# A change to a kernel

A Trainium2 kernel in Tile. Each change is traced through the code before it is run; then its result is given, and at the end why.

## The inputs

From the reference program:

~~~python
kernel_name = 'mk_xattn_ffn_d2_seqx_r4_1a9d7b'
~~~

The reference program's inputs, by name, type and shape:

~~~text
x: float32 [4, 512, 512]
ctx_1024: float32 [4, 512, 256]
L0_xattn_in_proj_w: float32 [512, 256]
L0_xattn_conv_w: float32 [512, 4]
L0_xattn_conv_b: float32 [512]
L0_xattn_x_proj_w: float32 [48, 512]
L0_xattn_dt_proj_w: float32 [512, 16]
L0_xattn_dt_proj_b: float32 [512]
L0_xattn_A_log: float32 [512, 16]
L0_xattn_D: float32 [512]
L0_ffn_gate_weight: float32 [64, 512]
L0_ffn_gate_up_proj: float32 [64, 384, 512]
L0_ffn_down_proj: float32 [64, 512, 192]
L0_ffn_similarity: float32 [64, 64]
L1_xattn_Wq: float32 [512, 2048]
L1_xattn_Wk: float32 [256, 2048]
L1_xattn_Wv: float32 [256, 2048]
L1_xattn_Wo: float32 [2048, 512]
L1_xattn_gq: float32 [128]
L1_xattn_gk: float32 [128]
L1_ffn_w1: float32 [2048, 512]
L1_ffn_w2: float32 [512, 2048]
~~~

## The kernel

This version passes the check below. Parts that the changes do not touch are left out, as marked.

~~~python
from contextlib import ExitStack
import concourse.bass as bass
import concourse.tile as tile
from concourse import mybir
from concourse._compat import with_exitstack
from concourse.masks import make_identity
F32 = mybir.dt.float32
F16 = mybir.dt.float16
BF16 = mybir.dt.bfloat16
I16 = mybir.dt.int16
I32 = mybir.dt.int32
U32 = mybir.dt.uint32
AF = mybir.ActivationFunctionType
ALU = mybir.AluOpType
AX = mybir.AxisListType
PSUM = bass.MemoryType.PSUM
DRAM = bass.MemoryType.DRAM
P = 128
B, S, DM = 4, 512, 512
NT = B * S // P
NC = DM // P
CTX = 256
EPS = 1e-5
DS, DC, DR = 16, 4, 16
NG = 4
# ... lines 26 to 37 stand in the diff
DH = 2048
RESET = 1e30
MAGIC = 12582912.0
class Common:
    def __init__(self, tc, pool):
        nc = tc.nc
        self.tc, self.nc, self.pool = tc, nc, pool
        self.ident = pool.tile([P, P], F32, name="ident")
        make_identity(nc, self.ident)
        self.ones = pool.tile([P, P], F32, name="ones")
        nc.vector.memset(self.ones, 1.0)
        self.half = pool.tile([P, 1], F32, name="mhalf")
        nc.vector.memset(self.half, -0.5)
    def gains(self, w):
        nc, pool = self.nc, self.pool
        g = pool.tile([HD, 2], F32, name="gains")
        nc.scalar.dma_start(g[:, 0:1], w["gq"])
        nc.scalar.dma_start(g[:, 1:2], w["gk"])
        self.gkq = pool.tile([HD, 1], F32, name="gkq")
        nc.gpsimd.tensor_tensor(self.gkq, g[:, 0:1], g[:, 1:2], ALU.mult)
        nc.gpsimd.tensor_scalar(self.gkq, self.gkq, HD ** -0.5, None, ALU.mult)
def rsqrt(nc, pool, out, v, tag):
    shape = list(out.shape)
    r = pool.tile(shape, F32, name=f"rs_r_{tag}", tag=f"rs_r_{tag}")
    t = pool.tile(shape, F32, name=f"rs_t_{tag}", tag=f"rs_t_{tag}")
    nc.scalar.activation(t, v, AF.Sqrt)
    nc.vector.reciprocal(r, t)
    nc.vector.tensor_tensor(t, r, r, ALU.mult)
    nc.vector.tensor_tensor(t, t, v, ALU.mult)
    nc.vector.tensor_scalar(t, t, -0.5, 1.5, ALU.mult, ALU.add)
    nc.vector.tensor_tensor(out, r, t, ALU.mult)
def layernorm_stats(nc, pool, xs, tag):
    n = len(xs)
    mv = pool.tile([P, n, 2], F32, name=f"mv_{tag}", tag=f"mv_{tag}")
    for i, x in enumerate(xs):
        st = pool.tile([P, 6], F32, name=f"st_{tag}", tag=f"st_{tag}")
        nc.vector.bn_stats(st, x)
        nc.vector.bn_aggr(mv[:, i, :], st)
    ve = pool.tile([P, n], F32, name=f"ve_{tag}", tag=f"ve_{tag}")
    nc.vector.tensor_scalar(ve, mv[:, :, 1], EPS, None, ALU.add)
    rstd = pool.tile([P, n], F32, name=f"rstd_{tag}", tag=f"rstd_{tag}")
    rsqrt(nc, pool, rstd, ve, tag)
    return mv, rstd
class Plan:
    def __init__(self):
        self.steps, self.count, self.now = [], 0, 0
    def at(self, time, f, *a):
        self.steps.append((time, self.count, f, a))
        self.count += 1
    def run(self):
        while self.steps:
            step = min(self.steps, key=lambda x: x[:2])
            self.steps.remove(step)
            self.now, _, f, a = step
            f(*a)
class Gate:
    W = E + SEL
    def __init__(self, cm, x_all, w, dr, const, work, row, psum):
        self.cm, self.x_all, self.dr = cm, x_all, dr
        self.work, self.row, self.psum = work, row, psum
        nc = self.nc = cm.nc
        self.gwT = const.tile([P, NC, E], F32, name="gwT")
        nc.sync.dma_start(self.gwT, w["gate_wT"].rearrange("(c p) e -> p c e", p=P))
        self.four = const.tile([P, TOPK], F32, name="four")
        nc.vector.memset(self.four, 2.0)
        self.s = {}
    def stats(self, t):
        nc = self.nc
        sts = self.work.tile([P, 6], F32, name="g_st")
        nc.vector.bn_stats(sts, self.x_all[:, t, :])
        mv = self.work.tile([P, 2], F32, name="g_mv")
        nc.vector.bn_aggr(mv, sts)
        ve = self.work.tile([P, 1], F32, name="g_ve")
        nc.gpsimd.tensor_scalar(ve, mv[:, 1:2], EPS, None, ALU.add)
        rstd = self.work.tile([P, 1], F32, name="g_rstd")
        nc.gpsimd.tensor_tensor(rstd, ve, self.cm.half, ALU.pow)
        self.s[t] = mv, rstd
    def norm(self, t):
        nc = self.nc
        mv, rstd = self.s[t]
# ... lines 118 to 125 left out
    def logits(self, t):
        nc = self.nc
        xT = self.row("xT").rearrange("p (c t) -> p c t", c=NC)
        nc.scalar.copy(xT, self.s[t])
# ... lines 130 to 132 left out
    def exps(self, t):
# ... lines 134 to 137 left out
        z = self.s[t] = self.work.tile([P, 3, self.W], F32, name="g_z")
        nc.gpsimd.memset(z[:, 0, E:], 2.0)
        nc.scalar.activation(z[:, 0, 0:E], pl, AF.Exp, bias=nmx)
    def top(self, t):
        nc = self.nc
        z = self.s.pop(t)
        top = self.work.tile([P, TOPK], F32, name="g_top")
# ... lines 145 to 153 left out
def ssm_phase(ctx, cm, x_all, w, kv, dr):
    tc, nc = cm.tc, cm.nc
    pool = {n: ctx.enter_context(tc.tile_pool(name=f"a_p{n}", bufs=n)) for n in (1, 2, 3, 4, 5, 6)}
    cp = ctx.enter_context(tc.tile_pool(name="a_const", bufs=1))
# ... lines 158 to 160 left out
    py = ctx.enter_context(tc.tile_pool(name="a_py", bufs=1, space=PSUM))
# ... lines 162 to 168 left out
    winT = pool[4].tile([P, KC, DM], F32, name="winT", tag="bb")
# ... lines 170 to 178 left out
    for at, rows_ in ((slice(0, DR), slice(0, DR)), (slice(R // 2, R), slice(DR, DR + 2 * DS))):
        nc.scalar.dma_start(xpT[:, :, at],
                            w["x_proj_wT"][:, rows_].rearrange("(c p) k -> p c k", p=P))
    dtT = cp.tile([DR + 1, DM], F32, name="dtT")
# ... lines 183 to 186 left out
    half = cp.tile([P, NC], F32, name="half")
    nc.vector.memset(half, -0.5)
    cm.gains(w)
    bc_dram = dp.tile([B, R // 2, S], F32, name="bc_dram")
    wcv_dram = dp.tile([P, KC, DC, DM], F32, name="wcv_dram")
# ... lines 192 to 202 left out
    def load_wcv(b, c):
        t = pool[2].tile([P, KC, DC, P], F32, name="wcvc")
        nc.sync.dma_start(t, wcv_dram[:, :, :, c * P:(c + 1) * P])
        st[b]["w"].append(t)
    def conv(b, c, parts):
        s = st[b]
        if 0 in parts:
            s["pin"] = ps.tile([P, S], F32, name="pin")
        for i in parts:
# ... lines 212 to 214 left out
    def take_conv(b, c):
        u = pool[6].tile([P, S], F32, name="u")
        nc.scalar.activation(u, st[b]["pin"], AF.Identity, bias=vecs["conv_b"][:, c:c + 1])
        st[b]["u"].append(u)
    def conv_0(c):
# ... lines 220 to 226 left out
        nc.scalar.copy(xin[:, DC - 1:], pin)
# ... lines 228 to 234 left out
        s["u"].append(u)
    def fold():
        cw = pool[4].tile([P, DC, DM], F32, name="cw", tag="cb")
        nc.sync.dma_start(cw, w["conv_wT"].unsqueeze(0).to_broadcast([P, DC, DM]))
        for k, tag in enumerate(("bb", "cb")):
            t = pool[4].tile([P, DC, DM], F32, name=f"wcv{k}", tag=tag)
            nc.gpsimd.tensor_tensor(t, winT[:, k:k + 1, :].to_broadcast([P, DC, DM]), cw,
# ... lines 242 to 250 left out
    def norm(b):
# ... lines 252 to 255 left out
        nc.gpsimd.tensor_tensor(s["rstd"], ve, half, ALU.pow)
# ... lines 257 to 259 left out
    def silu_gz(b):
        s = st[b]
        for c in range(NC):
# ... lines 263 to 265 left out
            s["gz"].append(gz)
# ... lines 267 to 274 left out
    def rows(b, g):
        for name, row in (("bb", g * NG), ("cb", DS + g * NG)):
# ... lines 277 to 279 left out
            st[b][name].append(t)
# ... lines 281 to 295 left out
    def steps_b(b, c):
# ... lines 297 to 305 left out
        s["delta"].append(delta)
        s["du"].append(du)
    VT = H // HG * (S // P)
    pvs, wvs = {}, {}
    def load_wv(n):
        g = n // (S // P) % (H // HG)
        cols = slice(g * HG * HD, (g + 1) * HG * HD)
        wvs[n // (S // P)] = t = pool[2].tile([P, KC, HG * HD], F32, name="Wv")
        nc.sync.dma_start(t, w["Wv"][:, cols].rearrange("(k p) e -> p k e", p=P))
    def values(b, n, Wv):
        g, kc = divmod(n, S // P)
        pv = pvs[b, n] = ps.tile([P, HG * HD], F32, name="pv")
        at = slice(DC - 1 + kc * P, DC - 1 + (kc + 1) * P)
# ... lines 319 to 321 left out
    def take_values(b, n):
        g, kc = divmod(n, S // P)
        v = pool[1].tile([P, HG * HD], F32, name="v")
        nc.scalar.copy(v, pvs.pop((b, n)))
        nc.sync.dma_start(kv["v"][b, g, :, kc, :], v)
    seq = [(b, c, i) for b in range(B) for c in range(NC) for i in range(NP)]
# ... lines 328 to 354 left out
    def turn_onto(yT, t, first, last):
        for lc in range(NC):
            nc.tensor.matmul(yT[:, lc, :], t[:, lc * P:(lc + 1) * P], cm.ident,
                             is_transpose=True, start=first and lc == 0, stop=last,
                             skip_group_check=True)
# ... lines 360 to 379 left out
    def take_gate(b, c):
        s = st[b]
        s["gzT"] = pool[1].tile([P, NC, P], F32, name="gzT")
        nc.scalar.copy(s["gzT"], s["pgz"])
# ... lines 384 to 388 left out
    def ahead(b, s):
# ... lines 390 to 412 left out
        if s == 20 and b + 1 < B:
            start(b + 1)
        if s == 20 and b + 1 == B:
            load_ctx(0, again=True)
        if s in (26, 28, 30, 31):
            rows(b, (26, 28, 30, 31).index(s))
# ... lines 419 to 424 left out
    def key_steps(b, s, ends):
        if 1 <= b < B - 1:
            for j, at in enumerate((3, 6, 11, 14)):
# ... lines 428 to 437 left out
        if b == B - 2 and ends and s in (18, 22):
            h = s - 18
            keys.load(h, h + HG, pool[2], "wcvc")
        if b == B - 1:
# ... lines 442 to 465 left out
    for g in range(DS // NG):
        rows(0, g)
    for b in range(1, B):
# ... lines 469 to 481 left out
    for q, (b, c, i) in enumerate(seq):
# ... lines 483 to 501 left out
        if b + 1 < B:
# ... lines 503 to 507 left out
        if q % 2:
            values((b + 1) % B, q % SL // 2, wvs[q // 8])
        elif q > 0:
            take_values(*last)
        last = (b + 1) % B, q % SL // 2
# ... lines 513 to 519 left out
    result(B - 1, NC - 1)
# ... lines 521 to 523 left out
def moe_phase(ctx, cm, x_all, w, kv, dr, out):
    tc, nc = cm.tc, cm.nc
    keep = ctx.enter_context(tc.tile_pool(name="b_keep", bufs=1))
    dp = ctx.enter_context(tc.tile_pool(name="b_dram", bufs=1, space=DRAM))
    y_dram = dp.tile([ROWS[E], DM], F32, name="y_dram")
    z_dram = dp.tile([NOV * P, DM], F32, name="z_dram")
    r = dict(wk=keep.tile([P, NT, TOPK], F32, name="wk"),
             pos=keep.tile([P, NT, TOPK], I32, name="pos"),
# ... lines 532 to 534 left out
             room=keep.tile([E, 1], F32, name="room"),
             many=keep.tile([1, 1], I32, name="many"))
    tern = Ternary(cm, keep, w)
    with ExitStack() as es:
        more = es.enter_context(tc.tile_pool(name="b_more", bufs=1))
# ... lines 540 to 545 left out
        many = nc.values_load(r["many"][0:1, 0:1], min_val=0, max_val=NOV)
        with tc.If(many > 0):
            rest(cm, x_all, w, dr["xn"], z_dram, r, many)
    with tc.manual_schedule():
        attend(cm, x_all, w, kv, y_dram, r["wk"], r["pos"], tern, out)
@with_exitstack
def combine(ctx, cm, x_all, y_dram, wk, pos):
    gp = ctx.enter_context(cm.tc.tile_pool(name="b_comb", bufs=8))
    for t in range(NT):
        for k in range(TOPK):
            combine_slot(cm, gp, x_all, y_dram, wk, pos, t, k)
def combine_slot(cm, pool, x_all, y_dram, wk, pos, t, k):
    nc = cm.nc
    yg = gather(nc, pool, "yg", DM, y_dram[:, :], pos[:, t, k:k + 1])
# ... lines 560 to 562 left out
def route(ctx, cm, x_all, w, kv, dr, r, more, keys, ex):
    tc, nc = cm.tc, cm.nc
    cp = ctx.enter_context(tc.tile_pool(name="r_const", bufs=1))
# ... lines 566 to 568 left out
    vec, gp, act, pe = nc.vector, nc.gpsimd, nc.scalar, nc.tensor
    plan = Plan()
    LOW, SL = 11, TOPK
# ... lines 572 to 575 left out
    def iota(shape, name, pattern, mult=0, dtype=I32):
# ... lines 577 to 579 left out
    def cast(t, name, dtype=F32):
        f = c[name] = cp.tile(list(t.shape), dtype, name=name)
        act.copy(f, t)
# ... lines 583 to 591 left out
    def made(name, shape, pattern, mult=0, dtype=F32):
# ... lines 593 to 599 left out
    def lanes():
        c["lanes"] = cp.tile([E, P], F16, name="lanes")
        act.copy(c["lanes"], c["lane"][0:E, :].to_broadcast([E, P]))
# ... lines 603 to 614 left out
    router = Gate(cm, x_all, w, dr, cp, p2, lambda n: p2.tile([P, DM], F32, name=f"g_{n}"),
# ... lines 616 to 618 left out
    def mask(t):
        z = router.top(t)
        vec.tensor_scalar(m48[:, t], z[:, 1:, 0:E], 0.0, None, ALU.is_lt)
# ... lines 622 to 630 left out
    def take_mask(h):
        act.copy(mT[:, h * HALF:(h + 1) * HALF, :], c["mT", h])
    def mapping():
# ... lines 634 to 657 left out
        vec.tensor_scalar(mapc, prim_c, 0.5, None, ALU.is_lt)
# ... lines 659 to 673 left out
    def ranks(h):
# ... lines 675 to 677 left out
        pe.matmul(pr.rearrange(f), c["onesb"], c["bias"].rearrange(f), start=True, stop=False,
                  skip_group_check=True)
        pe.matmul(pr.rearrange(f), c["before"], ch.rearrange(f), start=False, stop=False,
                  skip_group_check=True)
        for t in range((h + 1) * HALF - 1):
            n = min(HALF, (h + 1) * HALF - 1 - t)
            pe.matmul(pr[:, HALF - n:, :], c["ones"], bmid(chosen[:, t, :], n), start=False,
                      stop=t == (h + 1) * HALF - 2, skip_group_check=True)
    codes = r["codes"] = more.tile([P, NT, E], F32, name="codes")
    top = r["top"] = more.tile([P, NT, TOPK], F32, name="slot_codes")
    def code(h):
        at = slice(h * HALF, (h + 1) * HALF)
# ... lines 690 to 693 left out
    col = cp.tile([P, NT, TOPK], I16, name="slot_col")
    lin = cp.tile([P, NT, TOPK], I16, name="slot_lin")
    def decode(h):
        at = slice(h * HALF, (h + 1) * HALF)
        v = p2.tile([P, HALF, TOPK], I32, name="v")
        vec.tensor_scalar(v, top[:, at, :], -1.0, None, ALU.add)
        for out, op, by in ((col, ALU.arith_shift_right, 7), (lin, ALU.bitwise_and, P - 1)):
            t = p2.tile([P, HALF, TOPK], I32, name="v2")
# ... lines 702 to 723 left out
    def places():
# ... lines 725 to 729 left out
        vec.tensor_scalar(key, cnt, float(E), c["lane"][0:E, :], ALU.mult, ALU.subtract)
        ks = cp.tile([E, E], F32, name="keys")
        vec.scalar_tensor_tensor(ks, c["tot"], float(E), c["e"][0:E, :], ALU.mult, ALU.subtract)
        vec.tensor_scalar(ks, ks, key, None, ALU.is_gt)
        place = r["place"] = more.tile([E, 1], F32, name="place")
        vec.tensor_reduce(place, ks, AX.X, ALU.add)
        c["at"] = cp.tile([E, E], F16, name="at")
        vec.tensor_scalar(c["at"], c["e"][0:E, :], place, None, ALU.is_equal)
    def weight_rows():
        pp = small_psum([P, E])
        pe.matmul(pp, c["lanes"], c["at"], start=True, stop=True)
        rows = cp.tile([P, E], F32, name="rows")
        vec.tensor_scalar(rows, pp, float(P), c["lane"], ALU.mult, ALU.add)
        vec.tensor_copy(r["widx"], rows)
    def to_places():
        ls = cp.tile([P, 3, E], F16, name="ls")
        act.copy(ls, c["list"].rearrange("p (a e) -> p a e", a=3))
# ... lines 747 to 750 left out
        act.copy(lT, pl)
# ... lines 752 to 756 left out
    for t in range(NT):
        for name, d in zip(Gate.STEPS, (0, 2, 2.7, 3.8, 5.5, 7.2)):
# ... lines 759 to 774 left out
    plan.at(U + 5, places)
# ... lines 776 to 783 left out
class Keys:
    KC = CTX // P
    KB = S // P
    def __init__(self, cm, w, kv, small, row, psum, ctx, direct=None):
        self.cm, self.nc, self.w, self.kv = cm, cm.nc, w, kv
        self.small, self.row, self.psum, self.ctx, self.direct = small, row, psum, ctx, direct
        self.wk = {}
        self.pk = self.sq = self.pss = None
    def load(self, h0, h1, pool, tag):
        t = pool.tile([P, self.KC, (h1 - h0) * HD], F32, name="k_w", tag=tag)
        for h in range(h0, h1, HG):
            cols = slice(h * HD, min(h + HG, h1) * HD)
# ... lines 796 to 800 left out
        ctx, at = self.ctx(b)
# ... lines 802 to 812 left out
        self.nc.scalar.activation(sq, pk, AF.Square)
        self.nc.scalar.activation(kT, pk, AF.Copy, scale=self.cm.gkq)
        self.nc.sync.dma_start(self.kv["k"][b, h], kT)
        self.pk, self.sq = None, (b * H + h, sq)
    def squares(self):
        if self.sq is None:
            return
        i, sq = self.sq
        pss = self.psum([P, self.KB], "kpss")
        for j in range(self.KB):
            self.nc.tensor.matmul(pss[:, j:j + 1], sq[:, j * P:(j + 1) * P], self.cm.ones[:, 0:1],
                                  start=True, stop=True)
        self.sq, self.pss = None, (i, pss)
    def take(self):
        if self.pss is None:
            return
        i, pss = self.pss
        if self.direct is None:
            ms = self.small.tile([P, self.KB], F32, name="k_ms")
        else:
            ms, self.direct = self.direct[:, 0:self.KB], self.direct[:, self.KB:]
        self.nc.scalar.activation(ms, pss, AF.Copy, bias=EPS, scale=1.0 / HD)
        if self.direct is None:
            self.nc.sync.dma_start(self.kv["ms"][:, i * self.KB:(i + 1) * self.KB], ms)
        self.pss = None
def gather(nc, pool, name, width, table, index):
    n = index.shape[0]
    t = pool.tile([P, width], F32, name=name)
    nc.gpsimd.indirect_dma_start(out=t[0:n, :], out_offset=None, in_=table,
                                 in_offset=bass.IndirectOffsetOnAxis(ap=index, axis=0))
    return t
class Expert:
    def __init__(self, cm, wp, sp, yp, ps, pg, po, w, xn_dram):
        self.cm, self.nc = cm, cm.nc
        self.wp, self.sp, self.yp, self.ps, self.pg, self.po = wp, sp, yp, ps, pg, po
        self.w, self.xn_dram = w, xn_dram
    def load(self, widx, toks):
        s = {}
        self.load_rows(s, toks)
        self.load_weights(s, widx)
        return s
    def load_rows(self, s, toks):
        s["n"] = [t.shape[0] for t in toks]
        s["xg"] = [gather(self.nc, self.wp, f"xg{min(j, 1)}", DM, self.xn_dram[:, :], t)
                   for j, t in enumerate(toks)]
    def load_weights(self, s, widx):
        nc = self.nc
        s["wg"] = gather(nc, self.wp, "wg", NC * 2 * FI, self.w["gate_up"], widx).rearrange(
            "p (c f) -> p c f", c=NC)
        s["wd"] = gather(nc, self.wp, "wd", 2 * DM, self.w["down"], widx).rearrange(
            "p (j h) -> p j h", j=2)
    def turn_x(self, s, j):
        nc = self.nc
        if j >= len(s["n"]):
            return
        if j == 0:
            s["xT"] = self.sp.tile([P, NC, 3 * P], F32, name="xT")
        n = s["n"][j]
        pt = self.ps.tile([P, NC, P], F32, name="pt")
        for c in range(NC):
            nc.tensor.transpose(pt[:, c, 0:n], s["xg"][j][0:n, c * P:(c + 1) * P],
                                self.cm.ident[0:n, 0:n])
        out = s["xT"][:, :, j * P:j * P + n]
        (nc.vector.tensor_copy if j == 1 else nc.scalar.copy)(out, pt[:, :, 0:n])
    def gate_up(self, s, m):
        nc, n = self.nc, sum(s["n"])
        if m == 0:
            s["pg"] = []
            s["sg"] = self.sp.tile([P, 2, 3 * P], F32, name="sg")
            s["h"] = self.sp.tile([P, 2, 3 * P], F32, name="h")
        pgs, sg, h = s["pg"], s["sg"], s["h"]
        pg = self.pg.tile([P, 3 * P], F32, name="pg")
        for c in range(NC):
            nc.tensor.matmul(pg[:, 0:n], s["wg"][:, c, m * P:(m + 1) * P], s["xT"][:, c, 0:n],
                             start=c == 0, stop=c == NC - 1)
        pgs.append(pg)
        if m == 0:
            nc.scalar.activation(sg[:, 0, 0:n], pg[:, 0:n], AF.Silu)
        elif m == 1:
            nc.scalar.activation(sg[FL:, 1, 0:n], pg[0:FL, 0:n], AF.Silu)
# ... lines 893 to 899 stand in the diff
        pos = []
        for j, n in enumerate(s["n"]):
            po = self.po.tile([P, DM], F32, name="po")
# ... lines 903 to 912 stand in the diff
            nc.sync.dma_start(out, yo[0:n, :])
class Experts:
    def __init__(self, cm, w, dr, y_dram, r, wp):
        self.cm, self.w, self.dr, self.y_dram, self.r, self.wp = cm, w, dr, y_dram, r, wp
        self.st = [{} for _ in range(E)]
        self.ex = Expert(cm, wp, None, None, None, None, None, w, dr["xn"])
    def load_weights(self, i):
        if i < E:
            self.ex.load_weights(self.st[i], self.r["widx"][:, i:i + 1])
    def load_rows(self, i):
        if i < E:
            self.ex.load_rows(self.st[i], [
                self.r["tok"][0:min(P, ROOM[i] - j * P), j, i:i + 1]
                for j in range(BASE[i + 1] - BASE[i])])
    def run(self, tern, more, keys, kv):
        with ExitStack() as es:
            self.run_in(es, tern, more, keys, kv)
    def run_in(self, ctx, tern, more, keys, kv):
        cm, ex, st = self.cm, self.ex, self.st
        tc = cm.tc
        ex.sp = ctx.enter_context(tc.tile_pool(name="e_s", bufs=2))
        ex.yp = ctx.enter_context(tc.tile_pool(name="e_y", bufs=3))
        ex.ps = ctx.enter_context(tc.tile_pool(name="e_ps", bufs=2, space=PSUM))
        ex.pg = ctx.enter_context(tc.tile_pool(name="e_pg", bufs=3, space=PSUM))
        ex.po = ctx.enter_context(tc.tile_pool(name="e_po", bufs=3, space=PSUM))
        tp = ctx.enter_context(tc.tile_pool(name="e_t", bufs=2))
        kp = ctx.enter_context(tc.tile_pool(name="e_k", bufs=1))
        key_list = key_tasks(keys, self.w, kp, ex.ps)
        slots, norms = slot_tasks(cm, self.dr, kv, self.r, more, ex.ps)
        tasks = slots + tern.tasks(tp, ex.ps) + norms
        many = len(tasks)
        done = 0
        self.load_rows(0)
        self.load_rows(1)
        for i in range(E + 2):
            self.load_rows(i + 2)
            self.load_weights(i + 2)
            keys.take()
            for m in range(3):
                if 1 <= i <= E:
                    ex.gate_up(st[i - 1], m)
                if i < E:
                    ex.turn_x(st[i], m)
            if i >= 2 and key_list:
                key_list.pop(0)()
            if i >= 2:
                ends = list(range(ROWS[i - 2], ROWS[i - 1], P)) + [ROWS[i - 1]]
                ex.down(st[i - 2], [self.y_dram[r0:r1, :] for r0, r1 in zip(ends, ends[1:])])
                while tasks and done < (i - 1) * many / E:
                    tasks.pop(0)()
                    done += 1
            keys.squares()
        assert not tasks and not key_list
def key_tasks(keys, w, pool, ps):
    nc = keys.nc
    left = [(1, h) for h in range(H)] + [(b, h) for b in (2, 3) for h in range(HG, 2 * HG)]
    ctx = {}
    keys.row = lambda n: pool.tile([P, S], F32, name=f"k_{n}")
    keys.psum = lambda shape, name: ps.tile(shape, F32, name=name, tag="pt")
    keys.ctx = lambda b: (ctx[b], 0)
    def load(b0, h0, b, h):
        if b != b0:
            t = ctx[b] = pool.tile([P, CTX // P, S], F32, name="k_ctx")
            nc.sync.dma_start(t, w["ctxT"][:, b * S:(b + 1) * S].rearrange("(k p) s -> p k s",
                                                                           p=P))
        if h // HG != h0 // HG:
            keys.load(h // HG * HG, (h // HG + 1) * HG, pool, "k_w")
    def task(n):
        keys.task(*left[n])
        keys.evict()
        if n + 1 < len(left):
            load(*left[n], *left[n + 1])
    load(-1, -1, *left[0])
    return [lambda n=n: task(n) for n in range(len(left))]
def slot_tasks(cm, dr, kv, r, pool, ps):
    nc = cm.nc
    vec, gp, act, pe = nc.vector, nc.gpsimd, nc.scalar, nc.tensor
    c = {}
    codes, chosen = r["codes"], r["chosen"]
    wt = r["weights"] = pool.tile([P, NT, E], F32, name="wt")
# ... lines 993 to 1018 stand in the diff
        vec.tensor_copy(e, i)
        c["limit"] = pool.tile([E, 1], F32, name="s_limit")
        vec.tensor_tensor(c["limit"], room, e, ALU.add)
        vec.tensor_tensor(first, first, e, ALU.subtract)
    def many():
        pp = ps.tile([1, 1], F32, name="pmany", tag="pt")
        pe.matmul(pp, r["nov"], cm.ones[0:E, 0:1], start=True, stop=True)
        vec.tensor_copy(r["many"], pp)
    def row(name):
        d = pool.tile([E, E], F32, name="s_diag")
        vec.tensor_scalar(d, cm.ident[0:E, 0:E], c[name], None, ALU.mult)
        pp = ps.tile([P, E], F32, name="prow", tag="pt")
        pe.matmul(pp, cm.ones[0:E, :], d, start=True, stop=True)
        c[name] = pool.tile([P, E], F32, name=f"s_{name}_row")
        vec.tensor_copy(c[name], pp)
    def load():
        nc.sync.dma_start(wt, dr["z"][:, :, 0, 0:E].rearrange("t p e -> p t e"))
    def weigh(n):
        if n == 0:
            vec.tensor_tensor(wt, wt, r["m48"][:, :, 0, :], ALU.mult)
        elif n == 1:
            s = pool.tile([P, NT], F32, name="s_sum")
            vec.tensor_reduce(s, wt, AX.X, ALU.add)
            vec.tensor_scalar(s, s, 1e-12, None, ALU.max)
            vec.reciprocal(s, s)
            vec.tensor_tensor(wt, wt, s.unsqueeze(2).to_broadcast([P, NT, E]), ALU.mult)
    def remap(q):
        at = slice(q * NC, (q + 1) * NC)
        pt = ps.tile([E, NC, P], F32, name="pwT", tag="pt")
        for j in range(NC):
            pe.transpose(pt[:, j, :], wt[:, q * NC + j, :], cm.ident)
        wT = pool.tile([E, NC, P], F32, name="s_wT")
        act.copy(wT, pt)
        pw = ps.tile([P, NC, E], F32, name="pw", tag="pt")
        for j in range(NC):
            pe.matmul(pw[:, j, :], wT[:, j, :], r["map"], start=True, stop=True)
        act.copy(wt[:, at, :], pw)
    def inside(n):
        if n == 0:
            vec.tensor_tensor(tmp, codes, bmid(c["limit"], NT), ALU.is_le)
        elif n == 1:
            vec.tensor_tensor(tmp, tmp, chosen, ALU.mult)
        elif n == 2:
            vec.tensor_tensor(codes, codes, bmid(c["first"], NT), ALU.add)
        elif n == 3:
            vec.tensor_tensor(codes, codes, tmp, ALU.mult)
    def tops(q):
        for t in range(q * NC, (q + 1) * NC):
            vec.max(top[:, t, :], codes[:, t, :])
    def weight(k, n):
        if n == 0:
            vec.tensor_tensor(tmp, codes, top[:, :, k:k + 1].to_broadcast([P, NT, E]),
                              ALU.is_equal)
        elif n == 1:
            vec.tensor_tensor(tmp, tmp, wt, ALU.mult)
        else:
            vec.tensor_reduce(r["wk"][:, :, k:k + 1], tmp, AX.X, ALU.add)
    def finish():
        f = pool.tile([P, NT, TOPK], F32, name="s_f")
        vec.tensor_scalar(f, top, 0.5, None, ALU.is_ge)
        vec.tensor_tensor(r["wk"], r["wk"], f, ALU.mult)
        vec.tensor_scalar(f, top, -1.0, 0.0, ALU.add, ALU.max)
        vec.tensor_copy(r["pos"], f)
    KB = S // P
    late = {b * H + h for b, h in KEYS_LATE}
    cols = []
    for k in range(B * H + 1):
        if k < B * H and k not in late:
            if not cols or cols[-1][1] < k * KB:
                cols.append([k * KB, k * KB])
            cols[-1][1] += KB
    n = sum(c1 - c0 for c0, c1 in cols)
    def key_norms(step):
        if step == 0:
            c["rk"] = pool.tile([P, n], F32, name="krk")
            at = 0
            for c0, c1 in cols:
                nc.sync.dma_start(c["rk"][:, at:at + c1 - c0], kv["ms"][:, c0:c1])
                at += c1 - c0
        elif step == 1:
            rsqrt(nc, pool, c["rk"], c["rk"], "k")
        else:
# ... lines 1101 to 1103 left out
            rows = pool.tile([P, P], F32, name="krows")
            act.copy(rows[0:a1 - a0, :], pt[0:a1 - a0, :])
            at = 0
            for c0, c1 in cols:
                lo, hi = max(at, a0), min(at + c1 - c0, a1)
                if lo < hi:
                    nc.sync.dma_start(kv["r"][c0 + lo - at:c0 + hi - at, :],
                                      rows[lo - a0:hi - a0, :])
                at += c1 - c0
    calls = [(load,), (rooms,), (many,), (row, "limit"), (row, "first"), (weigh, 0), (weigh, 1)]
    calls += [(inside, n) for n in range(4)] + [(tops, q) for q in range(NT // NC)]
    calls += [(remap, q) for q in range(NT // NC)]
    calls += [(weight, k, i) for k in range(TOPK) for i in range(3)] + [(finish,)]
# ... lines 1117 to 1119 left out
def rest(ctx, cm, x_all, w, xn_dram, z_dram, r, many):
    tc, nc = cm.tc, cm.nc
    vec, gp = nc.vector, nc.gpsimd
    cp = ctx.enter_context(tc.tile_pool(name="o_const", bufs=1))
    p2 = ctx.enter_context(tc.tile_pool(name="o_p2", bufs=2))
    shape = [P, NT, TOPK]
    def iota(shape, name, pattern, mult=0, dtype=F32):
# ... lines 1127 to 1132 left out
    iota_b = iota([P, NOV], "b", [[1, NOV]])
    iota_b16 = iota([P, NOV], "b16", [[1, NOV]], dtype=F16)
# ... lines 1135 to 1137 left out
    tok = cp.tile([P, NOV], I32, name="o_tok")
    widx = cp.tile([P, NOV], I32, name="o_widx")
    with tc.tile_pool(name="o_ps", bufs=1, space=PSUM) as ps:
        ends = []
        for name, op in (("before", ALU.is_gt), ("upto", ALU.is_ge)):
# ... lines 1143 to 1149 left out
            ends.append(e)
        shift = cp.tile([E, 1], F32, name="o_shift")
        vec.tensor_scalar(shift, ends[0], float(P), r["room"], ALU.mult, ALU.subtract)
# ... lines 1153 to 1158 left out
        vec.tensor_scalar(diag, cm.ident[0:E, 0:E], r["room"], None, ALU.mult)
# ... lines 1160 to 1168 left out
        ef, inner, over, wo, row = (cp.tile(shape, F32, name=f"o_{n}")
                                    for n in ("ef", "inner", "over", "wo", "row"))
        vec.tensor_copy(ef, ei)
        vec.tensor_copy(inner, ri)
        for k in range(TOPK):
# ... lines 1174 to 1186 left out
        vec.tensor_scalar(row, row, float(1 << 15), None, ALU.add)
        vec.tensor_tensor(row, row, over, ALU.mult)
        vec.tensor_scalar(row, row, float(1 << 15), None, ALU.subtract)
        rowz = cp.tile(shape, F32, name="o_rowz")
        vec.tensor_scalar(rowz, row, 0.0, None, ALU.max)
        pos = cp.tile(shape, I32, name="o_pos")
        vec.tensor_copy(pos, rowz)
        rowi = cp.tile(shape, I32, name="o_rowi")
        vec.tensor_copy(rowi, row)
        parts = []
        for name, op, by in (("blk", ALU.arith_shift_right, 7), ("lin", ALU.bitwise_and, P - 1)):
# ... lines 1198 to 1201 left out
            parts.append(f)
        ptok = ps.tile([P, NOV], F32, name="o_ptok")
        for t in range(NT):
            for k in range(TOPK):
                ob = p2.tile([P, NOV], F16, name="o_ob")
                vec.tensor_scalar(ob, iota_b16, parts[0][:, t, k:k + 1], None, ALU.is_equal)
                ol = p2.tile([P, P], F16, name="o_ol")
                vec.tensor_scalar(ol, iota_p16, parts[1][:, t, k:k + 1], tokf[:, t:t + 1],
                                  ALU.is_equal, ALU.mult)
                nc.tensor.matmul(ptok, ol, ob, start=t == 0 and k == 0,
                                 stop=t == NT - 1 and k == TOPK - 1)
        vec.tensor_copy(tok, ptok)
        done = cp.tile([E, NOV], F32, name="o_done")
        vec.tensor_scalar(done, iota_b[0:E, :], ends[1], None, ALU.is_ge)
        pe = ps.tile([P, NOV], F32, name="o_pe")
        nc.tensor.matmul(pe, cm.ones[0:E, :], done, start=True, stop=True)
        rows = cp.tile([P, NOV], F32, name="o_rows")
        vec.tensor_scalar(rows, pe, float(E - 1), None, ALU.min)
        vec.tensor_scalar(rows, rows, float(P), lane, ALU.mult, ALU.add)
        vec.tensor_copy(widx, rows)
    zero = cp.tile([P, DM], F32, name="o_zero")
    vec.memset(zero, 0.0)
    for j in range(NOV):
# ... lines 1225 to 1230 left out
        at = wp.tile([P, 2], I32, name="o_at")
# ... lines 1232 to 1238 left out
    combine(cm, x_all, z_dram, wo, pos)
class Ternary:
# ... lines 1241 to 1247 left out
    def tasks(self, pool, ps):
# ... lines 1249 to 1258 left out
        loads = [(n, c) for n in range(2) for _ in range(2) for c in range(NC)]
        ready = []
        def fetch():
            if loads:
                ready.append(load(*loads.pop(0)))
# ... lines 1264 to 1267 left out
        def mean(n):
# ... lines 1269 to 1272 left out
            nc.vector.tensor_scalar(self.mean[n], pm, 1.0 / (DM * DH), EPS, ALU.mult, ALU.max)
# ... lines 1274 to 1290 left out
def attend(ctx, cm, x_all, w, kv, y_dram, wk, pos, tern, out):
# ... lines 1292 to 1294 left out
    pmm = ctx.enter_context(tc.tile_pool(name="c_pmm", bufs=3, space=PSUM))
    psc = ctx.enter_context(tc.tile_pool(name="c_psc", bufs=2, space=PSUM))
    ptr = ctx.enter_context(tc.tile_pool(name="c_ptr", bufs=2, space=PSUM))
    pav = ctx.enter_context(tc.tile_pool(name="c_pav", bufs=1, space=PSUM))
    W4 = HG * HD
    KB = S // P
    NG4 = H // HG
    half = pool[1].tile([P, HG], F32, name="half")
    nc.vector.memset(half, -0.5)
    groups = [(b, g) for b in range(B) for g in range(NG4)]
# ... lines 1305 to 1307 left out
    rows = [(t, k) for t in range(NT) for k in range(TOPK)]
    ygs = []
    def fetch(n):
        for _ in range(n):
            t, k = rows.pop(0)
            ygs.append((gather(nc, pool[4], "yg", DM, y_dram[:, :], pos[:, t, k:k + 1]), t, k))
    def add(n):
        for _ in range(n):
# ... lines 1316 to 1318 left out
    def stats(t, name):
# ... lines 1320 to 1326 left out
        nc.gpsimd.tensor_tensor(rstd, ve, half[:, 0:1], ALU.pow)
        st[name, t] = mv, rstd
    def normed(t, name):
        mv, rstd = st.pop((name, t))
        xn = st[name, t] = pool[1].tile([P, DM], F32, name=f"xn_{name}")
        nc.vector.tensor_scalar(xn, x_all[:, t, :], mv[:, 0:1], rstd, ALU.subtract, ALU.mult)
        return xn
    def turn_x(t):
# ... lines 1335 to 1339 left out
        nc.scalar.copy(xnTs[t], pt)
# ... lines 1341 to 1347 left out
    def load_o(b, g):
        s = st[b, g]
        s["Wo"] = pool[2].tile([P, HG, DM], F32, name="Wo")
        nc.sync.dma_start(s["Wo"], w["Wo"][g * W4:(g + 1) * W4, :].rearrange("(h p) e -> p h e",
                                                                             p=P))
    def load_kv(n):
        if n < len(heads):
# ... lines 1355 to 1358 left out
            first = (b * H + g * HG + h) * KB
            r = kv["r"][first:first + KB, :].rearrange("n p -> (n p)")
# ... lines 1361 to 1378 left out
    def norm_q(b, g):
# ... lines 1380 to 1384 left out
        nc.gpsimd.tensor_tensor(rq, ms, half, ALU.pow)
# ... lines 1386 to 1390 left out
    def turn_q(b, g, i):
# ... lines 1392 to 1398 left out
        nc.scalar.copy(s["qT"][:, :, i * P:(i + 1) * P], pt)
# ... lines 1400 to 1414 left out
    def turn(n, i):
        if i == 0:
            eTs[n] = pool[1].tile([P, KB, S], F32, name="eT")
        e, _ = es.pop((n, i))
# ... lines 1419 to 1421 left out
        nc.scalar.copy(eTs[n][:, :, i * P:(i + 1) * P], pt)
    def values(n):
        po = pav.tile([HD, S], F32, name="po")
        eT, v = eTs.pop(n), vs.pop(n)
        for kc in range(KB):
            nc.tensor.matmul(po, v[:, kc, :], eT[:, kc, :], start=kc == 0, stop=kc == KB - 1)
        oTs[n] = pool[7].tile([HD, S], F32, name="oT")
        nc.scalar.copy(oTs[n], po)
    def project(j, i, pool=pmm, tag="pmm"):
        b, g = groups[j]
        px = pool.tile([P, DM], F32, name="px", tag=tag)
# ... lines 1433 to 1452 left out
    def turn_b(qT, q, n, name):
# ... lines 1454 to 1456 left out
        nc.scalar.copy(qT, pt)
# ... lines 1458 to 1462 left out
    def ffn_xq(t):
        sc, de = ff.pop(t)
        xq = pool[1].tile([P, DM], BF16, name="xq")
# ... lines 1466 to 1494 left out
    def ffn_hq(t, n):
        hid, hq, sc, de = ff[t]
        at = slice(n * CH, (n + 1) * CH)
# ... lines 1498 to 1503 left out
    def ffn_down(t):
        *_, de = ff.pop(t)
        hT = ff.pop("hT")
        po = pmm.tile([P, DM], F32, name="pf", tag="pmm")
        for c in range(NH):
            nc.tensor.matmul(po, hT[:, c, :], w2[:, c, :], start=c == 0, stop=c == NH - 1)
        ff[t] = de, po
    def ffn_y(t):
        de, po = ff.pop(t)
        y = ff[t] = pool[1].tile([P, DM], F32, name="y", tag="sq" if t >= NT - NC else "xn_d")
        nc.vector.scalar_tensor_tensor(y, po, de, x_all[:, t, :], ALU.mult, ALU.add)
# ... lines 1515 to 1517 left out
    def put(where, u, f, *a):
        where.setdefault(u, []).append((f, *a))
    last = len(groups) - 1
    for n, (b, g, h) in enumerate(heads):
# ... lines 1522 to 1537 left out
        at = n % H
        if b + 1 < B:
            for k in range(3):
                if 0 <= 3 * (at - 2) + k < NC * TOPK:
                    put(back, u + k, add, 1)
            if 0 <= 3 * (at - 1) < NC * TOPK:
                put(back, u + 2, fetch, min(3, NC * TOPK - 3 * (at - 1)))
# ... lines 1545 to 1574 left out
    keys = Keys(cm, w, kv, small, lambda n: pool[7].tile([P, S], F32, name=f"k_{n}", tag="oT"),
                lambda shape, name: (pav if name == "kpss" else psc).tile(
                    shape, F32, name=name, tag="po" if name == "kpss" else "psc"),
                lambda b: (ctx_k[b], 0), direct=ms)
    first, end = KEYS_LATE[0][1], KEYS_LATE[-1][1] + 1
    load_ctx(2, "hq")
    keys.load(first, end, pool[1], "hid")
# ... lines 1582 to 1588 left out
    def later(time, f, *a):
        steps.append((time, len(steps), f, a))
    GAP, FLIGHT = 1.25, 3.5
    for n in range(NC * TOPK):
        later(n * GAP, fetch, 1)
        later(n * GAP + FLIGHT, add, 1)
    for i in range(NC):
        end = (i + 1) * TOPK * GAP + FLIGHT
        later(end, stats, i, "c")
        later(end + 2.5, normed, i, "c")
        later(end + 3, turn_x, i)
        for g, t in ((0, end + 4), (1, end + 9)):
# ... lines 1601 to 1604 left out
        later(end + 14, scores, 0, i)
        if i < KB - 1:
            later(end + 18, weights, 0, i)
        if i < KB - 2:
            later(end + 19, turn, 0, i)
# ... lines 1610 to 1616 left out
    def last_keys():
# ... lines 1618 to 1620 left out
        pr = pav.tile([n_ms, P], F32, name="pkr", tag="po")
        nc.tensor.transpose(pr, ms, cm.ident)
        rows = pool[7].tile([n_ms, P], F32, name="k_rows", tag="oT")
        nc.scalar.copy(rows, pr)
        for b in (2, 3):
            at = (b * H + first) * KB
            nc.sync.dma_start(kv["r"][at:at + n_ms // 2, :],
                              rows[(b - 2) * n_ms // 2:(b - 1) * n_ms // 2, :])
    for i, (b, h) in enumerate(KEYS_LATE):
        later(5 + 2.7 * i, some_keys, b, h)
    later(5 + 2.7 * len(KEYS_LATE), last_keys)
    for *_, f, a in sorted(steps, key=lambda x: x[:2]):
# ... lines 1633 to 1654 left out
    t0 = (B - 1) * NC
    def first(i):
# ... lines 1657 to 1660 left out
    for i in range(2):
        first(i)
# ... lines 1663 to 1665 left out
    for i in range(NC + 1):
# ... lines 1667 to 1689 left out
        if i + 2 < NC:
            first(i + 2)
@with_exitstack
def whole(ctx, tc, io):
    nc = tc.nc
    keep = ctx.enter_context(tc.tile_pool(name="keep", bufs=1))
    x_all = keep.tile([P, NT, DM], F32, name="x_all")
    cm = Common(tc, keep)
    dp = ctx.enter_context(tc.tile_pool(name="kv", bufs=1, space=DRAM))
    kv = dict(v=dp.tile([B, H // HG, P, S // P, HG * HD], F32, name="v_dram"),
              k=dp.tile([B, H, HD, S], F32, name="k_dram"),
              ms=dp.tile([P, B * H * (S // P)], F32, name="ms_dram"),
              r=dp.tile([B * H * (S // P), P], F32, name="r_dram"))
    dr = dict(xn=dp.tile([B * S, DM], F32, name="xn_dram"),
              z=dp.tile([NT, P, 3, Gate.W], F32, name="z_dram"))
# ... lines 1705 to 1707 left out
def kernel(**inputs):
# ... lines 1709 to 1718 left out
    arrays = {
        "x": get("x").reshape(B * S, DM),
        "ctxT": get("ctx_1024").reshape(B * S, CTX).T,
# ... lines 1722 to 1727 left out
        "dt_proj_b": get(a + "dt_proj_b").reshape(1, DM),
# ... lines 1729 to 1734 left out
        .reshape(E * P, 2 * DM),
# ... lines 1736 to 1749 left out
    io["out"] = nc.dram_tensor("out", (B * S, DM), F32, kind="ExternalOutput").ap()
# ... lines 1751 to 1753 left out
    return r.results[0]["out"].reshape(B, S, DM)
~~~

## The check

Each version is built for the chip and then run in the instruction-level simulator with its race detector on. The run must end, and the outputs must be finite and agree with the reference within bounds. A version can fail by a data race, a semaphore race, a deadlock, NaN or inf, wrong values, a read of memory that it has not written, or a refusal by the build. The simulator fills memory that was never written with NaN and refuses most reads of bytes that still belong to an earlier tile. Tile gives a tile its slot at its first write; tiles of one tag take their slots in the order in which the code first writes them, while other ready work may be reordered; a deadlock over slots is found when the kernel is built.

## Change 1, to the kernel above

~~~diff
--- before.py
+++ after.py
@@ -26,12 +26,15 @@
 E, TOPK, SEL, FI = 64, 8, 4, 192
 THRESH = 0.5
 FL = FI - P
-FIRST, THREE = ((96, 4), (64, 16), (32, 42)), 42
-ROOM = [2 * P + next((m for m, end in FIRST if i < end), 0) for i in range(E)]
+ROOMS = ((352, 2), (328, 4), (312, 8), (300, 12), (292, 16), (284, 24), (276, 30), (268, 36),
+         (264, 40), (256, 46), (248, 54), (240, 58), (232, E))
+THREE = 40
+LESS = [(m - less, end) for (m, end), less in zip(ROOMS, [m for m, _ in ROOMS[1:]] + [0])]
+ROOM = [next(m for m, end in ROOMS if i < end) for i in range(E)]
 BASE = [2 * i + min(i, THREE) for i in range(E + 1)]
 ROWS = [sum(ROOM[:i]) for i in range(E + 1)]
 NB = BASE[E]
-NOV = (B * S * TOPK - (P + 1)) // P
+NOV = (B * S * TOPK - (ROOM[-1] - P + 1)) // P
 H, HD = 16, 128
 HG = 4
 KEYS_LATE = [(b, h) for b in (2, 3) for h in range(8, H)]
@@ -893,7 +896,6 @@
             nc.vector.tensor_tensor(h[FL:, 1, 0:n], sg[FL:, 1, 0:n], pg[FL:, 0:n], ALU.mult)
         else:
             nc.vector.tensor_tensor(h[:, 0, 0:n], sg[:, 0, 0:n], pg[:, 0:n], ALU.mult)
-            n = s["n"][0]
             nc.scalar.copy(h[0:FL, 1, 0:n], h[FL:, 1, 0:n])
     def down(self, s, outs):
         nc = self.nc
@@ -903,10 +905,14 @@
             nc.tensor.matmul(po[0:n, :], s["h"][:, 0, j * P:j * P + n], s["wd"][:, 0, :],
                              start=True, stop=False)
             pos.append(po)
-        for j, n in enumerate(s["n"]):
-            half = slice(0, FL) if j == 0 else slice(FL, P)
-            nc.tensor.matmul(pos[j][0:n, :], s["h"][half, 1, j * P:j * P + n],
-                             s["wd"][half, 1, :], start=False, stop=True)
+        low, high, left, right = slice(0, FL), slice(FL, P), slice(0, DM // 2), slice(DM // 2, DM)
+        parts = [(0, low, slice(0, DM)), (1, high, slice(0, DM)), (2, low, left), (2, high, right)]
+        for j, half, at in parts:
+            if j < len(pos):
+                n = s["n"][j]
+                nc.tensor.matmul(pos[j][0:n, at], s["h"][half, 1, j * P:j * P + n],
+                                 s["wd"][half, 1, at], start=False, stop=True,
+                                 skip_group_check=j == 2)
         for j, (n, po, out) in enumerate(zip(s["n"], pos, outs)):
             yo = self.yp.tile([P, DM], F32, name="yo")
             (nc.scalar.copy if j == 1 else nc.vector.tensor_copy)(yo[0:n, :], po[0:n, :])
@@ -993,26 +999,24 @@
     tmp = pool.tile([P, NT, E], F32, name="slot_tmp")
     LOW = 11
     top = pool.tile([P, NT, TOPK], F32, name="slot_top")
-    def room_of(out, places, t):
-        vec.tensor_scalar(out, places, float(FIRST[0][1]), None, ALU.is_lt)
-        vec.tensor_scalar(out, out, float(FIRST[0][0] - FIRST[1][0]), float(2 * P), ALU.mult,
-                          ALU.add)
-        for (m, end), less in zip(FIRST[1:], [m for m, _ in FIRST[2:]] + [0]):
-            vec.tensor_scalar(t, places, float(end), float(m - less), ALU.is_lt, ALU.mult)
-            vec.tensor_tensor(out, out, t, ALU.add)
     def rooms():
         place, room, nov = r["place"], r["room"], r["nov"]
         t = pool.tile([E, 1], F32, name="s_t")
-        room_of(room, place, t)
+        for n, (less, end) in enumerate(LESS):
+            out = room if n == 0 else t
+            vec.tensor_scalar(out, place, float(end), float(less), ALU.is_lt, ALU.mult)
+            if n > 0:
+                vec.tensor_tensor(room, room, t, ALU.add)
         vec.tensor_tensor(nov, r["count"], room, ALU.subtract)
         vec.tensor_scalar(nov, nov, 0.0, None, ALU.max)
         vec.tensor_scalar(nov, nov, 63.5, 1.0 / P, ALU.add, ALU.mult)
         vec.tensor_scalar(nov, nov, MAGIC, MAGIC, ALU.add, ALU.subtract)
         first = c["first"] = pool.tile([E, 1], F32, name="s_first")
-        vec.tensor_scalar(first, place, float(2 * P), None, ALU.mult)
-        for (m, end), less in zip(FIRST, [m for m, _ in FIRST[1:]] + [0]):
-            vec.tensor_scalar(t, place, float(end), float(m - less), ALU.min, ALU.mult)
-            vec.tensor_tensor(first, first, t, ALU.add)
+        for n, (less, end) in enumerate(LESS):
+            out = first if n == 0 else t
+            vec.tensor_scalar(out, place, float(end), float(less), ALU.min, ALU.mult)
+            if n > 0:
+                vec.tensor_tensor(first, first, t, ALU.add)
         i = pool.tile([E, 1], I32, name="s_i")
         gp.iota(i, pattern=[[0, 1]], base=0, channel_multiplier=1 << LOW)
         e = c["lane"] = pool.tile([E, 1], F32, name="s_e")
~~~

### Trace

1. Hunks in order.
- Constants: `ROOMS`/`LESS` replace `FIRST`; `THREE` 42→40; `ROOM`, `BASE`, `ROWS`, `NB` follow; `NOV` gets a new formula. These size `y_dram`, `z_dram`, the token lists, `ptok` and `pe`.
- `gate_up`, m == 2: `n = s["n"][0]` is removed, so the ScalarE copy `h[FL:,1]`→`h[0:FL,1]` spans all columns.
- `down`: the second matmuls follow `parts`; block 2 is split into (low, left) and (high, right), both into `pos[2]`, tag `po`, pool `e_po`, bufs=3.
- `rooms`: `room_of` is removed; `room` and `first` are summed from `LESS`.

2. Constants by hand. `ROOM`: places 0-1 get 352, 2-3 get 328, 36-39 get 264, 40-45 get 256, 58-63 get 232. `BASE[i+1]-BASE[i]` is 3 for i<40, else 2. `load_rows` takes `min(P, ROOM[i] - j * P)`:
- i=0: 128, 128, 96.
- i=39: 128, 128, 8.
- i=40: 128, 128.
- i=63: 128, 104.
All counts are positive, and 352 ≤ 3·P=384 fits `xT`, `pg`, `sg` and `h`. `ends` for i=39 has offsets 0, 128, 256, 264, three slices; for i=40 it has 0, 128, 256, two slices; for i=63 it has 0, 128, 232. Slices match blocks.

3. `ROWS[E]` = 704+656+1248+1200+1168+2272+1656+1608+1056+1536+1984+960+1392 = 17440, against 16384+384+768+832 = 18368 before. `NB` = 168 against 170. Both shrink.

4. Does `NOV` still bound the overflow blocks? `nov` = round((x+63.5)/128): x=0 gives 0.496→0, x=1 gives 0.504→1, x=128 gives 1.496→1, so it is ceil(x/128). An overflowing expert with count c needs ceil((c−room)/128) ≤ (c−(room−127))/128 blocks. Room ≥ 232 gives c−105, and the new formula is (16384−105)//128 = 127. The old formula is (16384−129)//128 = 126 for room 256, the same construction. `ptok` [P,127] fp32 is 508 B, inside a bank.

5. `LESS` = (24,2), (16,4), (12,8), (8,12), (8,16), (8,24), (8,30), (4,36), (8,40), (8,46), (8,54), (8,58), (232,64).
- `room`: place 0 sums everything, 120+232 = 352. Place 39 gives 8·4+232 = 264. Place 63 gives 232, since 63<64.
- `first` = Σ less·min(place,end): place 2 gives 704 = `ROWS[2]`. Place 64 would give 48+64+96+96+128+192+240+144+320+368+432+464+14848 = 17440 = `ROWS[E]`.
- n=0 writes `room` and `first` directly, and `t` is written before each add. All are VectorE SBUF operands on partitions 0-63, with dependencies tracked by Tile. `room` ≤ 352 < 2^11, so `limit` = room+e does not spill into the expert field.

6. Tighter rooms: can `many` become positive? The total room is 17440 for at most 16384 assignments. A count above its room goes to `rest`, which reads `r["room"]` from the device and is gated by `tc.If(many > 0)`. The counts depend on input data, and parts of `rest` and the list building in `route` are left out.

7. The widened copy. Who writes `h[FL:,1,0:n]`? At m==1, `tensor_tensor(h[FL:, 1, 0:n], sg[FL:, 1, 0:n], pg[FL:, 0:n])` does so with n = `sum(s["n"])`, before m==2. The copy reads exactly that range and fills `h[0:FL,1,0:n]`. The read `h[low,1,256:256+n2]` of block 2 is therefore written, and 256+n2 = sum n. The removed line was only an assignment, so no wait goes with it.

8. Values of the split. Block 0 used `wd[0:64,1,:]` and block 1 used `wd[64:128,1,:]` for the same 64 hidden rows, so both halves hold the same weights over all 512 columns. Left from low and right from high cover columns 0-255 and 256-511 once each.

9. Written-bits for `pos[2]`. The `start=True` matmul writes `po[0:n,:]`, which clears the bank on the quadrants it touches and sets all 512 columns. Both halves have `start=False` and add onto set bits. The Trainium skill, "PSUM — Partial Sum Buffer", states that the last-matmul flag leaves the bits alone, so `stop=True` on the left half does not harm the right. `skip_group_check=j == 2` is meant to cover the doubled stop. The arithmetic closes.

10. Row tiles. The Trainium skill, "TensorE: Matmul & The Clock Gate", states that the row tile follows the start partition of the operands. It also states that matmuls in distinct row groups run concurrently, starting a few ns apart. With FL=64, `low` is the row tile at partition 0 and `high` the row tile at 64. TensorE order for i=0:
- full K=128 into `pos[0]`, `pos[1]`, `pos[2]` (three live tiles, banks A, B, C);
- low→A, high→B;
- low→C columns 0-255, then high→C columns 256-511.
Before the change the tail was low→A, high→B, high→C. Each bank got one half-height write, and neighbours from different row tiles went to different banks.

11. Do the last two collide? `po` is [P,512] fp32, 2 KiB, one bank. Both writes target partitions `0:n`. For i=0 (n=96) that is quadrants 0-2, for i=20 (n=28) quadrant 0, and for i=39 (n=8) quadrant 0. They share bank and quadrant and come from different row tiles of one 64-row tiling mode. The Trainium skill, "PSUM — Partial Sum Buffer", states that different row tiles may not use one bank at once and that software must synchronise them. It adds that different addresses within a bank and quadrant still collide, so disjoint columns do not help.

12. Does anything separate them? They are adjacent entries of `parts`, with no instruction between them. Their column ranges `left` and `right` are disjoint, so no data dependency links them. Tile gives two TensorE instructions queue order only, which is not enough across row tiles. In-order start and end do not prevent overlap. The `yo` evacuation waits on both but does not order one against the other. The suspicion stands: a bank conflict at the first `down`, loop i=2, expert place 0, repeated for all 40 three-block places.

13. Remaining places. Places 40-63 skip j=2 through `j < len(pos)` and keep low→A, high→B. `e_po` still holds three tiles in three slots, so no slot deadlock arises. SBUF tile shapes in the expert pools are unchanged, and the `NOV` tiles grow by one column.

14. Weighing. Indices, room sums, written ranges and accumulation bits close. The fault found is the unsynchronised pair low→`pos[2]` left and high→`pos[2]` right in one bank, present on every schedule from the first expert, ahead of any data-dependent overflow effect. The forecast is a PSUM bank conflict reported as a data race. A refusal at build for the same pair, or a detector that overlooks it, is less likely.

Verdict before the run: it fails with a data race (chance of passing: 30 in 100).

### Result

The version failed with a data race.

~~~text
PsumBankConflict: PSUM bank conflict (core 0): PE WRITE(po_5348) and the earlier PE WRITE(po_5348) both use PSUM bank 6, partitions 0-31, and nothing orders them: the earlier instruction is PE instruction #2206 and engine PE is only synchronized with PE instructions through #2190. PSUM collision: two Tensor Engine matmuls from different row tiles (stationary operands at SBUF partitions 0 and 64, tiling mode 64x128) write the same PSUM bank quadrant (partitions 0-95 and 0-95) without ordering. The PE array runs different row tiles of one tiling mode concurrently; on trn2 this is NRT error 1004 (PSUM_COLLISION) at 4 or more fp32 columns per matmul and silently wrong sums at 1-2 columns.
Prior Instruction I-5352 :  PE Matmult out=[dt.float32@po_5348_set:[[512, 96], [1, 256]]] in=[dt.float32@wd_4903_set+512:[[1024, 64], [1, 256]], dt.float32@h_5235_set+640:[[768, 64], [1, 96]]] start_tensor_calc=False stop_tensor_calc=True tile_size=(64, 128) tile_position=(0, 0) 
Current Instruction I-5353 :  PE Matmult out=[dt.float32@po_5348_set+256:[[512, 96], [1, 256]]] in=[dt.float32@wd_4903_set+66304:[[1024, 64], [1, 256]], dt.float32@h_5235_set+49792:[[768, 64], [1, 96]]] start_tensor_calc=False stop_tensor_calc=True tile_size=(64, 128) tile_position=(64, 0)  update:S[PE_49]+=2
~~~

## Trying a fix

Steps 10 to 12 found this fault. I-5352 (`low`, `tile_position=(0, 0)`) and I-5353 (`high`, `(64, 0)`) write disjoint halves of `po_5348` in bank 6, partitions 0-95, with nothing ordering them. A repair must give `pos[2]` one row tile; the pools already hold eight banks.

~~~diff
--- before.py
+++ after.py
@@ -906,12 +906,10 @@
                              start=True, stop=False)
             pos.append(po)
-        low, high, left, right = slice(0, FL), slice(FL, P), slice(0, DM // 2), slice(DM // 2, DM)
-        parts = [(0, low, slice(0, DM)), (1, high, slice(0, DM)), (2, low, left), (2, high, right)]
-        for j, half, at in parts:
+        low, high = slice(0, FL), slice(FL, P)
+        for j, half in enumerate((low, high, low)):
             if j < len(pos):
                 n = s["n"][j]
-                nc.tensor.matmul(pos[j][0:n, at], s["h"][half, 1, j * P:j * P + n],
-                                 s["wd"][half, 1, at], start=False, stop=True,
-                                 skip_group_check=j == 2)
+                nc.tensor.matmul(pos[j][0:n, :], s["h"][half, 1, j * P:j * P + n],
+                                 s["wd"][half, 1, :], start=False, stop=True)
         for j, (n, po, out) in enumerate(zip(s["n"], pos, outs)):
             yo = self.yp.tile([P, DM], F32, name="yo")
~~~

Each bank now gets one half-height matmul: low for blocks 0 and 2, high for block 1. Block 2 reads `h[0:FL, 1]`, which the widened copy fills, and adds all 512 columns once to the group opened by `start=True`. No tile or bank is added. The remaining risk is a fault that the early stop hid, in the smaller rooms, the offsets or the left-out list building; the arithmetic printed for them closes, so a pass is likely. Chance of passing: 88 in 100.

The patched version passed the check.

The pass confirms the cause and shows no fault of the patched version in the simulator; the patched version was not run on a chip. The patch cures the fault, since block 2's second matmul now uses the `low` row tile alone. The try's "must" is too strong: an order enforced between the two half-height matmuls would also keep them apart. It gives up the column split of block 2 over two row tiles and keeps the widened copy, which that matmul needs. The new rooms and `NOV` passed with it, but no run tested them alone.

## Why change 1 failed

The rule is that of the message and of the PSUM page cited in step 11: different row tiles of one tiling mode must not write one bank × quadrant unsynchronised. Before the change, block 2 had a single `high` matmul after its full-height one, so within one `down` the two half-height row tiles never shared a bank. On trn2 the failing pair, 256 columns wide, would raise error 1004, by the message.

The trace in hindsight. Steps 10 to 12 decided it, and they hold: adjacent matmuls from two row tiles, a shared bank and quadrant, and only queue order between them.

The result settles both doubts of step 14: the build accepted the pair and the detector reported it.

Three steps rested on unseen lines or a guess:
- Step 6 rested on left-out lines of `rest` and `route`.
- Step 8 inferred the duplicated `wd` halves from the old reads, since the host layout is left out. The patched version reads the low half for block 2, where the kernel before the change read the high half, and still agrees with the reference.
- Step 9 assumed what `skip_group_check` covers. The patched version no longer passes it in `down`, so its pass does not test that.

Step 12's "expert place 0" is likely; 96 rows fit places 0 and 1.

To carry over. When matmuls of one tiling mode take operands that start at SBUF partitions of different row tiles, such as 0 and 64, check whether any two of them that nothing orders beyond the queue write the same PSUM bank and quadrant. Disjoint columns and TensorE queue order do not separate row tiles.
